# A change to a kernel

A Trainium2 kernel in raw Bass for eight cores. Each change is traced through the code before it is run; then its result is given, and at the end why.

## The inputs

From the reference program:

~~~python
kernel_name = 'mk_hybrid_d1_jaxref_1024_4c5985'
~~~

The reference program's inputs, by name, type and shape, before any split over the cores:

~~~text
L0_attn_a_x: float32 [8, 2048, 1024]
L0_attn_a_w_in: float32 [3072, 1024]
L0_attn_a_b_in: float32 [3072]
L0_attn_a_w_out: float32 [1024, 1024]
L0_attn_a_b_out: float32 [1024]
L0_attn_b_ln_g: float32 [1024]
L0_attn_b_ln_b: float32 [1024]
L0_attn_b_Wq: float32 [1024, 1024]
L0_attn_b_Wkv: float32 [1024, 128]
L0_attn_b_null_kv: float32 [2, 64]
L0_attn_b_null_attn_bias: float32 [16]
L0_attn_b_pb_w0: float32 [1, 1024]
L0_attn_b_pb_b0: float32 [1024]
L0_attn_b_pb_ln0_g: float32 [1024]
L0_attn_b_pb_ln0_b: float32 [1024]
L0_attn_b_pb_w1: float32 [1024, 1024]
L0_attn_b_pb_b1: float32 [1024]
L0_attn_b_pb_ln1_g: float32 [1024]
L0_attn_b_pb_ln1_b: float32 [1024]
L0_attn_b_pb_w2: float32 [1024, 16]
L0_attn_b_pb_b2: float32 [16]
L0_attn_b_Wo: float32 [1024, 1024]
L0_attn_b_out_ln_g: float32 [1024]
L0_attn_b_out_ln_b: float32 [1024]
L0_ffn_gate_W: float32 [1024, 8]
L0_ffn_W1: float32 [8, 1024, 512]
L0_ffn_b1: float32 [8, 512]
L0_ffn_W2: float32 [8, 512, 1024]
L0_ffn_b2: float32 [8, 1024]
L0_ffn_Ws1: float32 [1024, 512]
L0_ffn_bs1: float32 [512]
L0_ffn_Ws2: float32 [512, 1024]
L0_ffn_bs2: float32 [1024]
L0_ffn_route_scale: float32 []
~~~

## The kernel

This version passes the check below. Parts that the changes do not touch are left out, as marked.

~~~python
import contextlib
import numpy as np
import concourse.bass as bass
import concourse.mybir as mybir
from concourse.bass_utils import run_bass_kernel_spmd
F32 = mybir.dt.float32
BF16 = mybir.dt.bfloat16
AF = mybir.ActivationFunctionType
Alu = mybir.AluOpType
AX = mybir.AxisListType.X
NCORES = 8
L = 2048
D = 1024
NLT = 16
NHEAD = 16
DH = 64
# ... lines 17 to 22 stand in the diff
    nc = bass.Bass("TRN2", target_bir_lowering=False)
    def din(name, shape, dtype=F32):
        return nc.dram_tensor(name, shape, dtype, kind="ExternalInput").ap()
    X = din("x", [L, D])
# ... lines 27 to 29 left out
    BoutR = din("b_out_row", [1, D])
# ... lines 31 to 61 left out
    PbB2 = din("pb_b2c", [16, 1])
    PbW0T = din("pb_w0T", [128, 8])
    B0R = din("pb_b0_row", [1, D])
# ... lines 65 to 72 stand in the diff
    WinT_b = dscr("winT_b", [24, 128, 8, 128]).ap()
    WoutT_b = dscr("woutT_b", [8, 128, 1024]).ap()
    W1_b = dscr("w1_b", [8, 128, 4, 8, 128]).ap()
# ... lines 76 to 83 stand in the diff
    stack = contextlib.ExitStack()
    sm = {n: stack.enter_context(nc.semaphore(n)) for n in (
        "a_exp", "a_oproj", "a_pj", "a_pjm", "a_qk", "a_ratio", "a_recip",
# ... lines 87 to 89 left out
        "b_proj", "b_qev", "b_qk", "b_rb", "b_rec", "b_res",
        "b_rstd", "b_sumsq", "b_var", "b_vev", "b_vlog",
        "b_vmm", "b_vones", "b_vrev", "b_wscaled", "c_ones", "c_rs",
# ... lines 93 to 100 stand in the diff
        "ln_trans", "p_center", "p_l0", "p_l1",
        "p_l1_ev", "p_l2", "p_lnst",
        "p_act", "p_dve", "p_pe", "d_aw",
        "p_mask", "p_max", "p_mlog", "p_mrstd", "p_norm", "p_post",
        "p_silu0", "p_silu1", "p_sq", "p_stat", "p_tbl", "p_texp", "p_zero",
        "d_prow",
    )}
    for n in (
        "d_w1", "d_w2", "d_xs",
    ):
        sm[n] = [stack.enter_context(nc.semaphore(f"{n}{i}"))
                 for i in range(3)]
    for n in ("d_ys", "d_yg"):
        sm[n] = [stack.enter_context(nc.semaphore(f"{n}{i}"))
                 for i in range(4)]
    sm["d_x"] = [stack.enter_context(nc.semaphore(f"d_x{i}"))
                 for i in range(4)]
    sm["d_win"] = [stack.enter_context(nc.semaphore(f"d_win{i}"))
                   for i in range(6)]
    sm["d_eb"] = [stack.enter_context(nc.semaphore(f"d_eb{i}r"))
                  for i in range(4)]
    def sbuf(name, shape, dtype):
        return stack.enter_context(nc.sbuf_tensor(name, shape, dtype))
    stream = sbuf("stream", [128, NLT, 1024], F32)
    xnT = sbuf("xnT", [128, 8, 2048], BF16)
    arA = sbuf("arA", [128, 24576], BF16)
    arB = sbuf("arB", [128, 8192], BF16)
    arC = sbuf("arC", [128, 10240], BF16)
    arD = sbuf("arD", [128, 6144], BF16)
# ... lines 130 to 158 left out
        "p (a b) -> p a b", b=4)
    Sa = sbuf("Sa", [128, 2, 64], F32)
    Ra = sbuf("Ra", [128, 2, 64], F32)
# ... lines 162 to 172 stand in the diff
    psB = psB_h.ap()
    psA_bf = psA_h.ap().bitcast(BF16)
    psB_bf = psB_h.ap().bitcast(BF16)
    def cb(ar, off, shape):
        v = ar.ap()[:, off:off + int(np.prod(shape))]
        if len(shape) > 1:
            names = " ".join(f"d{i}" for i in range(len(shape)))
            v = v.rearrange(f"p ({names}) -> p {names}",
                            **{f"d{i}": s for i, s in enumerate(shape)})
        return v
    def cf(ar, off, shape):
        v = ar.ap().bitcast(F32)[:, off // 2:off // 2 + int(np.prod(shape))]
        if len(shape) > 1:
            names = " ".join(f"d{i}" for i in range(len(shape)))
            v = v.rearrange(f"p ({names}) -> p {names}",
                            **{f"d{i}": s for i, s in enumerate(shape)})
        return v
# ... lines 190 to 215 left out
    wring = cb(arC, 0, [6, 8, 128])
    esum = [cf(arC, 6144, [1024]), xn_tok.ap().rearrange(
        "p a c -> p (a c)").bitcast(F32)]
    escr = cb(arD, 0, [1024])
    RhT = cb(arD, 1024, [2, 128])[0:32, :, :]
    hsel = cb(arD, 1280, [16, 128])[0:32, :, :]
    boutR = cb(arD, 3328, [1024])[0:1, :]
    xtok = cb(arA, 0, [16, 1024])
    hsh = cb(arA, 16384, [2, 4, 512])
    ws1 = cb(arB, 0, [4, 8, 128])
# ... lines 226 to 232 stand in the diff
    ysb = cf(arA, 16384, [4, 1024])
    yg = [cf(arD, 0, [1024]), cf(arD, 2048, [1024]), cf(arD, 4096, [1024]),
          cf(arC, 6144, [1024])]
    xnTf = xnT.ap().rearrange("p a c -> p (a c)")
    w1r = [arC.ap()[:, 0:4096], xnTf[:, 0:4096], xnTf[:, 4096:8192]]
    w2r = [arC.ap()[:, 4096:8192], xnTf[:, 8192:12288], xnTf[:, 12288:16384]]
# ... lines 239 to 244 stand in the diff
    rs16 = [cf(arD, 5376 + 32 * i, [16]) for i in range(8)]
    rs8 = [cf(arD, 5632 + 16 * i, [8]) for i in range(3)]
    rcmp8 = cf(arD, 5680, [8, 8])
    rte = cf(arD, 5808, [NTILE])
# ... lines 249 to 254 stand in the diff
    ywork = cf(arD, 0, [1024])
    optT = xnT
    wq = cb(arB, 0, [8, 1024])
    wores = cb(arB, 0, [8, 1024])
    wkk = cb(arC, 0, [8, 128])
    wv = cb(arC, 1024, [8, 64])
    outg_b = cb(arC, 0, [1024])
    outb_b = cb(arC, 1024, [1024])
    kT = cb(arC, 2048, [2048])
    vA = cb(arC, 4096, [16, 128])
    ering = cb(arC, 6144, [3, 2, 512])
# ... lines 266 to 337 left out
    FFN_LN = (1, 3)
    def slot_loads(f, j):
        return f * ((NTILE - j % 3 + 2) // 3) + j // 3 + 1
    def ys_loads(f, i, q=0):
        return f * ((2 * NTILE - i + 3) // 4) + q // 4
    def ln_stats(v, st, lt):
        pa, g = lt % 2, (st - 1) * 16 + lt
        v.bn_stats(bnst[:, 2 * pa, :], stream[:, lt, 0:512])
        v.bn_stats(bnst[:, 2 * pa + 1, :],
                   stream[:, lt, 512:1024]).then_inc(sm["ln_stats"], 1)
# ... lines 348 to 351 left out
    def ln_rstd(a, st, lt):
        pa, g = lt % 2, (st - 1) * 16 + lt
        a.wait_ge(sm["ln_aggr"], g + 1)
        if g >= 2:
            a.wait_ge(sm["ln_norm"], g + 15)
        a.activation(lnscr[:, 4 * pa + 2:4 * pa + 3],
                     lnscr[:, 4 * pa + 1:4 * pa + 2], AF.Ln,
                     bias=eps2b[:] if st == 2 else epsb[:],
                     scale=1.00001 if st == 2 else 1.0
                     ).then_inc(sm["ln_log"], 1)
        a.wait_ge(sm["ln_log"], g + 1)
        a.activation(lnscr[:, 4 * pa + 3:4 * pa + 4],
                     lnscr[:, 4 * pa + 2:4 * pa + 3], AF.Exp,
                     scale=-0.5).then_inc(sm["ln_rstd"], 1)
# ... lines 366 to 369 left out
    def ln_norm(v, st, lt):
        pa, g = lt % 2, (st - 1) * 16 + lt
        v.wait_ge(sm["ln_rstd"], g + 1)
        v.tensor_scalar(xrow(st, lt), stream[:, lt, :],
# ... lines 374 to 376 left out
                        ).then_inc(sm["ln_norm"], 1)
    def ln_transpose(t, st, lt):
        base = 2048 + (lt % 2) * 1024
        t.wait_ge(sm["ln_norm"], st * 16 + lt + 1)
# ... lines 381 to 393 left out
        for i, lt in enumerate(lts):
# ... lines 395 to 398 left out
    def sync_prog(e):
        for dst, src in [(w0T, PbW0T), (posc, PosC),
# ... lines 401 to 406 left out
                         (routef[:], RouteF)]:
            e.dma_start(dst, src).then_inc(sm["d_const"], 16)
        e.wait_ge(sm["p_zero"], 1)
        e.wait_ge(sm["p_dve"], 11)
        for r in range(3):
# ... lines 412 to 429 stand in the diff
            e.dma_start(ebv(g, 0, n),
                        bass.AP(TBLh, (g % 8) * 2 * TW,
# ... lines 432 to 465 stand in the diff
        e.wait_ge(sm["p_zero"], 1)
        for r, src in enumerate([PbW0, B0R, OnesR]):
            e.dma_start(wrow[32 * r:32 * r + 1, :], src
                        ).then_inc(sm["d_cast"], 16)
        for dst, src in [(pbw2[:], PbW2t),
                         (ident[:], Ident), (gatesb[:], GateW),
                         (lnbTb[:], LnB), (nkz, NulKZ), (vnul, VNulP),
                         (flip, Flip), (routeb[:], RouteB)]:
# ... lines 474 to 489 left out
    def gpsimd_attn_a(e):
        e.wait_ge(sm["p_tbl"], 4)
# ... lines 492 to 494 left out
        for j in range(24):
# ... lines 496 to 502 left out
            if j == 11:
                for d_, s_ in [(W1_b, W1t), (Ws1_b, Ws1t), (W2_b, W2t),
                               (Ws2_b, Ws2t)]:
                    e.dma_start(d_, s_).then_inc(sm["d_ffn_cast"], 16)
    def gpsimd_ffn(e, f):
        e.wait_ge(sm["a_res" if f == 0 else "b_res"], 32 if f == 0 else 16)
# ... lines 509 to 550 stand in the diff
                    ).then_inc(sm["d_wq"], 16)
        e.wait_ge(sm["f_w2"], 2 * NTILE)
        e.dma_start(wkk, Wkkt).then_inc(sm["d_wkv"], 16)
        e.dma_start(wv, Wvt).then_inc(sm["d_wkv"], 16)
    def gpsimd_attn_b(e):
# ... lines 556 to 560 left out
        e.dma_start(outg_b, OutLnG.broadcast_to([128, D])
# ... lines 562 to 589 left out
        for lt in range(12, 16):
# ... lines 591 to 596 left out
    def tensor_pos_l0(e, rc, fcs):
        if rc > 1:
            e.wait_ge(sm["p_tbl"], rc - 1)
# ... lines 600 to 643 left out
    def tensor_attn_a(e):
        def job(kind, p, i):
# ... lines 646 to 672 left out
            mm.then_inc(sm["a_pjm"], 1)
        e.wait_ge(sm["ln_copy"], 16)
        e.wait_ge(sm["p_tbl"], 4)
# ... lines 676 to 678 left out
        for v in range(256):
# ... lines 680 to 684 left out
            for mc in range(2):
                for h in range(2):
                    hs = slice(64 * h, 64 * h + 64)
                    mm = e.matmul(abank(2 * v + h)[:, ts(mc, 512)],
# ... lines 689 to 691 left out
                    if mc == 1:
                        mm.then_inc(sm["a_qk"], 1)
# ... lines 694 to 698 left out
        for lt in range(NLT):
            if lt % 4 == 0:
                e.wait_ge(sm["a_pj"], A_INDEX[("spread", 7, lt // 4)] + 1)
            for dc in range(2):
# ... lines 703 to 706 left out
                for pp in range(0 if lt >= 12 else 7, 8):
                    mm = e.matmul(ps, vT[:, pp, ts(lt)],
# ... lines 709 to 711 left out
                if lt >= 12:
                    mm = e.matmul(ps, ones1[:], boutR[0:1, ts(dc, 512)],
                                  start=False, stop=True)
                mm.then_inc(sm["a_oproj"], 1)
    def tensor_ffn(e, f):
        st = FFN_LN[f]
        def gate(lt):
            e.wait_ge(sm["ln_copy"], st * 16 + lt + 1)
            for k in range(8):
                mm = e.matmul(psB[:, ts(lt, 8)], xnT[:, k, ts(lt)],
                              gatesb[:, k, :], start=(k == 0), stop=(k == 7))
            mm.then_inc(sm["f_gl"], 1)
        def shared1(lc):
            for m in range(4):
                if lc > 0:
                    e.wait_ge(sm["f_sgelu"], f * 16 + lc * 4 - 3 + m)
                for k in range(8):
                    mm = e.matmul(psA[:, ts(m, 512)], ws1[:, m, k, :],
                                  xnT[:, k, ts(lc, 512)],
                                  start=(k == 0), stop=(k == 7))
                mm.then_inc(sm["f_sw1"], 1)
        def shared2(lc):
            e.wait_ge(sm["f_sgelu"], f * 16 + lc * 4 + 4)
            for lt in range(4 * lc, 4 * lc + 4):
                if lt >= 2:
                    e.wait_ge(sm["f_sres"], f * 16 + lt - 1)
                for dc in range(2):
# ... lines 739 to 742 left out
                                 ws2[:, hc, ts(dc, 512)],
                                 start=(hc == 0), stop=False)
                    mm = e.matmul(o, g_extT[:, ts(lt)], b2e[:, ts(dc, 512)],
# ... lines 746 to 752 stand in the diff
                o = 2048 + a * 1024
                for k in range(8):
                    mm = e.transpose(psA_bf[:, o + k * 128:o + k * 128 + 128],
                                     xs[:, j % 3, a, ts(k)], ident[:])
                mm.then_inc(sm["f_t"], 1)
        def first(j):
            e.wait_ge(sm["d_w1"][j % 3], slot_loads(f, j) * 16)
            e.wait_ge(sm["f_xt"], 2 * (f * NTILE + j) + 2)
            for m in range(4):
                if j >= 1:
                    e.wait_ge(sm["f_gelu"],
                              4 * (f * NTILE + j - 1) + (m | 1) + 1)
                for k in range(8):
                    o = m * 1024 + k * 128
                    mm = e.matmul(psA[:, ts(m, 256)],
                                  w1r[j % 3][:, o:o + 128], xT[:, j % 2, k, :],
                                  start=(k == 0), stop=(k == 7))
                mm.then_inc(sm["f_w1"], 1)
        def second(j):
            e.wait_ge(sm["d_w2"][j % 3], slot_loads(f, j) * 16)
            e.wait_ge(sm["f_gelu"], 4 * (f * NTILE + j) + 4)
            for a in range(2):
                if j >= 1:
                    e.wait_ge(sm["f_yev"], 2 * (f * NTILE + j - 1) + a + 1)
                for dc in range(2):
                    for hc in range(4):
                        o = hc * 1024 + dc * 512
                        mm = e.matmul(psB[:, a * 1024 + dc * 512:
# ... lines 781 to 784 left out
                mm.then_inc(sm["f_w2"], 1)
        for lt in range(NLT):
# ... lines 787 to 789 left out
        gate(NLT - 1)
        e.wait_ge(sm["d_ws"], (f + 1) * 32)
        shared1(0)
        e.wait_ge(sm["f_m"], f + 1)
# ... lines 794 to 796 left out
        e.matmul(psB[:, 256:384], before, mb, start=True, stop=False)
        e.matmul(psB[:, 256:384], totb, tbefore, start=False, stop=True)
# ... lines 799 to 811 stand in the diff
        for lc in range(2, 4):
            shared1(lc)
# ... lines 814 to 816 left out
        rows(0)
        for j in range(NTILE):
            if j + 1 < NTILE:
                rows(j + 1)
# ... lines 821 to 824 left out
    def tensor_bproj(e, c, i):
# ... lines 826 to 832 left out
        for k in range(8):
            w = wkk[:, k, :] if i == 0 else wq[:, k, ts(i - 1)]
            mm = e.matmul(psA[:, ts(n % 4, 512)], w, xnT[:, k, ts(c, 512)],
                          start=(k == 0), stop=(k == 7))
        mm.then_inc(sm["b_proj"], 1)
    def tensor_bvalues(e, c):
        if c >= 1:
            e.wait_ge(sm["b_vev"], c)
        for j in range(4):
            for k in range(8):
                mm = e.matmul(psB[:, ts(j, 64)], xnT[:, k, ts(4 * c + j)],
                              wv[:, k, :], start=(k == 0), stop=(k == 7))
        mm.then_inc(sm["b_vmm"], 1)
# ... lines 846 to 851 left out
    def tensor_attn_b(e):
        e.wait_ge(sm["f_yev"], 2 * NTILE)
# ... lines 854 to 860 left out
        for k in range(8):
            mm = e.matmul(psB[0:1, 64:128], lnbTb[:, k:k + 1], wv[:, k, :],
                          start=(k == 0), stop=(k == 7))
        mm.then_inc(sm["b_bias_mm"], 1)
# ... lines 865 to 867 left out
        for lt in range(4):
# ... lines 869 to 886 left out
        def scores(g, n, t):
# ... lines 888 to 901 left out
            mm.then_inc(sm["b_qk"], 1)
        def values(g, n, t, r):
# ... lines 904 to 919 left out
            mm.then_inc(sm["b_av"], 1)
# ... lines 921 to 929 left out
        for lt in range(NLT):
# ... lines 931 to 933 left out
            for i in range(8):
                for dc in range(2):
                    mm = e.matmul(ybank(lt)[:, ts(dc, 512)],
# ... lines 937 to 939 left out
            mm.then_inc(sm["b_oproj"], 1)
    def scalar_prog(e):
        for lt in range(NLT):
# ... lines 943 to 947 left out
        e.activation(rcol[:, 2, :], rcol[:, 3, :], AF.Ln, bias=epsb[:],
                     scale=1.0).then_inc(sm["p_act"], 1)
# ... lines 950 to 953 left out
        for rc in range(4):
# ... lines 955 to 963 left out
            if rc == 0:
                e.wait_ge(sm["p_lnst"], 17)
                e.activation(lnb[:, 0, :], lnmv[:, :, 1], AF.Ln, bias=epsb[:],
                             scale=1.0).then_inc(sm["p_act"], 1)
# ... lines 968 to 973 left out
            for lt in range(4 * rc, 4 * rc + 4):
                if lt >= 4:
                    e.wait_ge(sm["ln_trans"], lt - 3)
                e.activation(xrow(0, lt), stream[:, lt, :], AF.Identity,
                             bias=lnb[:, 2, lt:lt + 1],
                             scale=lnb[:, 1, lt:lt + 1]
                             ).then_inc(sm["ln_norm"], 1)
# ... lines 981 to 988 left out
            for fc in range(8):
                e.wait_ge(sm["p_norm"], rc * 8 + fc + 1)
                e.activation(xh1[:, rc % 2, fc, :], h0[:, fc, :], AF.Silu,
                             bias=pbc[:, 5, fc:fc + 1],
                             scale=pbc[:, 4, fc:fc + 1]
# ... lines 994 to 996 left out
        e.activation(tblsb[:, 127:2175], tbl32, AF.Exp, bias=tb16[:, 1:2],
                     scale=1.0).then_inc(sm["p_texp"], 1)
        scalar_attn_a(e)
# ... lines 1000 to 1005 stand in the diff
                     bias=pbb2c[0:16, :], scale=1.0).then_inc(sm["p_tbl"], 1)
    def scalar_pos_silu0(e, rc):
        if rc >= 2:
            e.wait_ge(sm["p_l2"], rc - 1)
        for fc in range(8):
            e.wait_ge(sm["p_l0"], rc * 8 + fc + 1)
            e.activation(xh1[:, rc % 2, fc, :], psA[:, ts(fc % 2, 512)],
                         AF.Silu, bias=pbc[:, 2, fc:fc + 1],
                         scale=pbc[:, 1, fc:fc + 1]
                         ).then_inc(sm["p_silu0"], 1)
    def scalar_attn_a(e):
        for u in range(512):
# ... lines 1018 to 1027 left out
            else:
                if v >= 2:
                    e.wait_ge(sm["a_red"], v - 1)
                e.activation(esum[v % 2], abank(u), AF.Exp, bias=-CSTAB,
                             scale=0.125).then_inc(sm["a_exp"], 1)
    def scalar_ffn(e, f):
        for lt in range(NLT):
            ln_rstd(e, FFN_LN[f], lt)
        e.wait_ge(sm["f_gl"], (f + 1) * 16)
        e.activation(rt[0].rearrange("p a b -> p (a b)"), psB[:, 0:128],
                     AF.Sigmoid).then_inc(sm["f_sig"], 1)
        for lc in range(4):
            for m in range(4):
                e.wait_ge(sm["f_sw1"], f * 16 + lc * 4 + m + 1)
                if lc >= 2:
                    e.wait_ge(sm["f_sw2"], f * 16 + (lc - 2) * 4 + 4)
                e.activation(hsh[:, lc % 2, m, :], psA[:, ts(m, 512)],
                             AF.Gelu, bias=bs1T[:, m:m + 1], scale=1.0
                             ).then_inc(sm["f_sgelu"], 1)
        e.wait_ge(sm["f_b1"], f + 1)
        for j in range(NTILE):
            for m in range(4):
                e.wait_ge(sm["f_w1"], 4 * (f * NTILE + j) + (m | 1) + 1)
# ... lines 1051 to 1057 stand in the diff
            ln_rstd(e, 2, lt)
        e.wait_ge(sm["b_bias_ev"], 1)
        for c in range(4):
            for i in range(1, 9):
# ... lines 1062 to 1065 left out
                e.activation(qT[:, i - 1, ts(c, 512)], psA[:, ts(n % 4, 512)],
                             AF.Identity, bias=bqk[:, i - 1:i], scale=1.0
# ... lines 1068 to 1080 left out
        for g in range(NGEN):
            p = g % 8
            for n, t, r in slots(g):
# ... lines 1084 to 1090 left out
                else:
# ... lines 1092 to 1094 left out
                    e.activation(ering[:, r % 3, :, a:512],
                                 sbank(n)[:, :, a:512], AF.Exp, bias=-CSTAB,
                                 scale=0.125).then_inc(sm["b_exp"], 1)
# ... lines 1098 to 1100 left out
        def rstd(lt):
            e.wait_ge(sm["b_var"], 2 * lt + 2)
            e.activation(onrm[:, lt, 3:4], onrm[:, lt, 2:3], AF.Ln,
                         bias=epsb[:], scale=1.0).then_inc(sm["b_vlog"], 1)
            e.wait_ge(sm["b_vlog"], lt + 1)
            e.activation(onrm[:, lt, 2:3], onrm[:, lt, 3:4], AF.Exp,
                         scale=-0.5).then_inc(sm["b_rstd"], 1)
        for lt in range(NLT):
# ... lines 1109 to 1111 left out
            e.activation(biased[:, 0:1024], ybank(lt), AF.Identity,
                         scale=1.0 / 1024.0, accum_out=onrm[:, lt, 0:1]
# ... lines 1114 to 1121 left out
        rstd(NLT - 1)
    def vector_prog(e):
        for t, val in [(ones1, 1.0), (onesc, 1.0), (cm8, -CSTAB),
# ... lines 1125 to 1131 stand in the diff
        e.tensor_copy(rs_b[:], psB[:, 0:1]).then_inc(sm["c_rs"], 1)
        b0T = pbc[:, 0, :]
        e.tensor_tensor(pco[:, 0, :], w0T, w0T, Alu.mult)
# ... lines 1135 to 1139 left out
        e.tensor_reduce(pcs[:, 0:5], pco, axis=AX, op=Alu.add
# ... lines 1141 to 1150 left out
        e.tensor_scalar(rcol[:, 1, :], posc, pc5[:, 0:1], pc5[:, 5:6],
                        op0=Alu.mult, op1=Alu.add).then_inc(sm["p_dve"], 1)
# ... lines 1153 to 1157 left out
        e.tensor_scalar(rcol[:, 1, :], rcol[:, 2, :], pc5[:, 2:3], None,
                        op0=Alu.add).then_inc(sm["p_dve"], 1)
        e.wait_ge(sm["p_dve"], 7)
        e.tensor_tensor(rcol[:, 3, :], rcol[:, 1, :], rcol[:, 5, :],
                        Alu.subtract).then_inc(sm["p_dve"], 1)
# ... lines 1163 to 1174 left out
        for lt in range(NLT):
# ... lines 1176 to 1188 left out
        e.wait_ge(sm["p_tbl"], 4)
# ... lines 1190 to 1195 left out
        e.tensor_scalar(tb16[:, 3:4], tb16[:, 2:3], tb16[:, 1:2], -CSTAB,
                        op0=Alu.add, op1=Alu.add).then_inc(sm["p_max"], 1)
# ... lines 1198 to 1203 left out
        for lt in range(NLT):
# ... lines 1205 to 1247 left out
    def vector_attn_a(e):
# ... lines 1249 to 1273 left out
        for v in range(256):
# ... lines 1275 to 1279 left out
            e.tensor_reduce(Sa[:, p % 2, col:col + 1], esum[v % 2],
                            axis=AX, op=Alu.add).then_inc(sm["a_red"], 1)
            if v % 32 == 31:
                sa, ra = Sa[:, p % 2, :], Ra[:, p % 2, :]
                e.wait_ge(sm["a_red"], v + 1)
                e.tensor_tensor(sa[:, 0:32], sa[:, 0:32], sa[:, 32:64],
                                Alu.add).then_inc(sm["a_sum"], 1)
# ... lines 1287 to 1294 left out
        for n in range(32):
            ps = (psA, psB)[n % 6 // 4][:, ts(n % 6 % 4, 512)]
            dst = stream[:, n // 2, ts(n % 2, 512)]
            e.wait_ge(sm["a_oproj"], n + 1)
            e.scalar_tensor_tensor(dst, ps, 1.0, dst, op0=Alu.mult,
                                   op1=Alu.add).then_inc(sm["a_res"], 1)
        e.wait_ge(sm["a_res"], 32)
    def vector_route(e, f):
# ... lines 1303 to 1309 stand in the diff
            e.wait_ge(sm["f_rt"], n[0])
        def over8(x):
            return x.unsqueeze(2).broadcast_to([128, 16, 8])
        def over16(x):
            return x.unsqueeze(1).broadcast_to([128, 16, 8])
        e.wait_ge(sm["f_sig"], f + 1)
        done(e.tensor_scalar(sc, sg, rs_b[:, 0:1], None, op0=Alu.mult))
        done(e.tensor_reduce(m1, sc, axis=AX, op=Alu.max))
        done(e.tensor_tensor(eq, sc, over8(m1), Alu.is_equal))
        done(e.tensor_tensor(cd, eq, over16(em8), Alu.mult))
        done(e.tensor_reduce(a1, cd, axis=AX, op=Alu.min))
# ... lines 1321 to 1323 left out
        done(e.tensor_reduce(m2, sc2, axis=AX, op=Alu.max))
        done(e.tensor_tensor(eq, sc2, over8(m2), Alu.is_equal))
        done(e.tensor_tensor(cd, eq, over16(em8), Alu.mult))
        done(e.tensor_reduce(a2, cd, axis=AX, op=Alu.min))
        done(e.tensor_tensor(oh2, over16(em8), over8(a2), Alu.is_equal))
        e.tensor_tensor(mb.rearrange("p (a b) -> p a b", a=16), oh1, oh2,
                        Alu.add).then_inc(sm["f_m"], 1)
        e.tensor_tensor(tot, m1, m2, Alu.add).then_inc(sm["f_gsum"], 1)
        e.wait_ge(sm["f_tot"], f + 1)
        e.tensor_copy(totb, psB[:, 128:256]).then_inc(sm["f_totb"], 1)
        e.wait_ge(sm["f_gsum"], f + 1)
        done(e.reciprocal(inv, tot))
        e.wait_ge(sm["f_rank"], f + 1)
        done(e.tensor_tensor(
            rcmp8, psB[:, 384:392].unsqueeze(2).broadcast_to([128, 8, 8]),
            bnd.unsqueeze(1).broadcast_to([128, 8, 8]), Alu.is_gt))
        done(e.tensor_reduce(nt, rcmp8, axis=AX, op=Alu.add))
        done(e.tensor_tensor(rcmp8, low, nt.unsqueeze(1)
                             .broadcast_to([128, 8, 8]), Alu.mult))
        done(e.tensor_reduce(base, rcmp8, axis=AX, op=Alu.add))
        e.tensor_tensor(incl, base, nt, Alu.add)
        done(e.scalar_tensor_tensor(
            pos, over16(base), 256.0,
            psB[:, 256:384].rearrange("p (a b) -> p a b", a=16),
            op0=Alu.mult, op1=Alu.add))
        e.tensor_tensor(eq, oh1, pos, Alu.mult)
# ... lines 1350 to 1358 stand in the diff
        done(e.tensor_tensor(eq, oh2, over8(gwt[:, 1, :]), Alu.mult))
# ... lines 1360 to 1375 stand in the diff
        done(e.tensor_tensor(
            rb1, roh.unsqueeze(2).broadcast_to([128, NTILE, 4, 8]),
            b1T[:].rearrange("p (e m) -> p m e", m=4).unsqueeze(1)
# ... lines 1379 to 1385 stand in the diff
        e.wait_ge(sm["f_gtr"], f + 1)
        e.tensor_copy(g_extT, psB_bf[0:9, 2048:4096]
                      ).then_inc(sm["f_gext"], 1)
        for lt in range(NLT):
            e.wait_ge(sm["f_sw2"], f * 16 + lt + 1)
            for dc in range(2):
                o = stream[:, lt, ts(dc, 512)]
# ... lines 1393 to 1397 left out
        def rows(j):
            for a in range(2):
                e.wait_ge(sm["f_t"], 2 * (f * NTILE + j) + a + 1)
                if j >= 2:
                    e.wait_ge(sm["f_w1"], 4 * (f * NTILE + j - 2) + 4)
                e.tensor_copy(xT[:, j % 2, :, ts(a)],
                              psA_bf[:, 2048 + a * 1024:3072 + a * 1024]
                              .rearrange("p (k c) -> p k c", k=8)
                              ).then_inc(sm["f_xt"], 1)
        def results(j):
            for a in range(2):
                q = 2 * j + a
                e.wait_ge(sm["f_w2"], 2 * (f * NTILE + j) + a + 1)
                if f * 4 + q >= 4:
                    e.wait_ge(sm["d_ys"][q % 4], ys_loads(f, q % 4, q) * 16)
                e.tensor_copy(ysb[:, q % 4, :],
                              psB[:, a * 1024:a * 1024 + 1024]
                              ).then_inc(sm["f_yev"], 1)
# ... lines 1416 to 1422 left out
    def vector_combine(e, f, lt):
        for c in range(2):
            i = 2 * lt + c
            e.wait_ge(sm["d_yg"][i % 4], (f * 8 + i // 4 + 1) * 16)
            if c == 1:
                e.wait_ge(sm["f_first"], f * 16 + lt + 1)
# ... lines 1429 to 1431 left out
            op.then_inc(sm["f_first" if c == 0 else "f_res"], 1)
    def vector_bkv(e, c, step):
        if step == 0:
            e.wait_ge(sm["b_proj"], c * 9 + 1)
            e.tensor_scalar(
# ... lines 1437 to 1439 left out
                bqk[:, 8:9], None, op0=Alu.add).then_inc(sm["b_kev"], 1)
# ... lines 1441 to 1443 left out
            e.tensor_tensor(vtmp,
                            psB[:, 0:256].rearrange("p (a d) -> p a d", a=4),
                            bass.AP(bvb, 0, [[64, 128], [0, 4], [1, 64]]),
                            Alu.add).then_inc(sm["b_vev"], 1)
# ... lines 1448 to 1452 left out
    def vector_attn_b(e):
        e.memset(vA[:, :, 64:128], 1.0).then_inc(sm["b_vones"], 1)
        vector_combine(e, 0, 0)
        e.wait_ge(sm["f_res"], 1)
# ... lines 1457 to 1467 left out
        for lt in range(NLT):
            ln_norm(e, 2, lt)
            if lt + 1 < NLT:
                vector_combine(e, 0, lt + 1)
                e.wait_ge(sm["f_res"], lt + 2)
# ... lines 1473 to 1530 left out
        for lt in range(NLT):
# ... lines 1532 to 1544 left out
            e.scalar_tensor_tensor(stream[:, lt, :], yw, onrm[:, lt, 2:3],
                                   stream[:, lt, :], op0=Alu.mult,
                                   op1=Alu.add).then_inc(sm["b_res"], 1)
# ... lines 1548 to 1555 left out
def _host_prep(inputs):
# ... lines 1557 to 1584 left out
        np.concatenate([b2, bs2.reshape(1, D)], axis=0))
# ... lines 1586 to 1594 left out
        np.concatenate([Wk, Wk], axis=1).reshape(8, 128, 128)
# ... lines 1596 to 1627 left out
    d["pos_col"] = np.ascontiguousarray(
        np.arange(L, dtype=f).reshape(16, 128).T)
    d["ones_row"] = np.ones((1, D), f)
    d["pb_b0_row"] = gi("L0_attn_b_pb_b0").reshape(1, D)
# ... lines 1632 to 1635 left out
        hs[1, qt, qt, 64:128] = 1.0
    d["headsel"] = np.ascontiguousarray(hs.reshape(32, 2048))
    i8, i128 = np.arange(8), np.arange(128)
# ... lines 1639 to 1652 stand in the diff
    shared = _host_prep(inputs)
    x = np.asarray(inputs["L0_attn_a_x"], np.float32)
    nc = build_nc()
    in_maps = []
    for core in range(NCORES):
# ... lines 1658 to 1661 left out
    return np.stack([res.results[c]["out"] for c in range(NCORES)], axis=0)
~~~

## The check

Each version is built for the chip and then run in the instruction-level simulator with its race detector on. The run must end, and the outputs must be finite and agree with the reference within bounds. A version can fail by a data race, a semaphore race, a deadlock, NaN or inf, wrong values, a read of memory that it has not written, or a refusal by the build. The simulator fills memory that was never written with NaN and refuses most reads of bytes that still belong to an earlier tile. The race detector takes semaphore waits and drains, with what follows from them, as order. Queue order serves between TensorE's matmuls and transposes, except in the row-tile case below; on another engine it does not order a compute instruction's write after an earlier compute instruction's read, whatever the distance. It also counts as data races, when nothing orders them, two engines on one PSUM bank and 32-partition quadrant, reads included; two matmuls from different row tiles of one tiling mode into one bank and quadrant; and two Pool instructions in which different Q7 cores both read or both write the same 16 partitions, the cores being counted from each operand's start partition. A wait on an engine's compute instruction covers its earlier compute instructions. Most reads of SBUF or PSUM bytes last written under another tensor's name are refused, padding included.

## Change 1, to the kernel above

~~~diff
--- before.py
+++ after.py
@@ -17,6 +17,9 @@
 CSTAB = 8.0
 TW = 2176
 NTILE = 4096 // 256 + 7
+NCOL = 2 * NTILE
+TILE = [8 * (k % 3) + k // 3 for k in range(NTILE)]
+NYS = 4096 + 128 * NCOL
 def ts(i, n=128):
     return slice(i * n, (i + 1) * n)
 def build_nc():
@@ -65,8 +68,8 @@
     PosC = din("pos_col", [128, 16])
     Ident = din("ident", [128, 128])
     HeadSel = din("headsel", [32, 2048])
-    RouteF = din("route_f", [128, 112])
-    RouteB = din("route_b", [128, 392])
+    RouteF = din("route_f", [128, 230])
+    RouteB = din("route_b", [128, 536])
     OUT = nc.dram_tensor("out", [L, D], F32, kind="ExternalOutput").ap()
     def dscr(name, shape, dtype=BF16):
         return nc.dram_tensor(name, shape, dtype, kind="Internal")
@@ -76,8 +79,8 @@
     W2_b = dscr("w2_b", [8, 128, 4, 1024]).ap()
     Ws1_b = dscr("ws1_b", [128, 4, 8, 128]).ap()
     Ws2_b = dscr("ws2_b", [128, 4, 1024]).ap()
-    XS = dscr("xs", [NTILE * 256, D]).ap()
-    YS = dscr("ys", [NTILE * 256, D], F32).ap()
+    XN = dscr("xn", [L, D]).ap()
+    YS = dscr("ys", [NYS, D], F32).ap()
     TBLh = dscr("tbl", [NHEAD, TW])
     TBL = TBLh.ap()
     NBh = dscr("nullb", [NHEAD, 1], F32)
@@ -93,8 +96,8 @@
         "d_cast", "d_const", "d_eb0",
         "d_ffn_cast", "d_nb", "d_out", "d_outln",
         "d_pbw1", "d_tbl", "d_wkv", "d_wo", "d_wq",
-        "d_b2", "d_scat", "d_ws", "d_zero", "f_b1", "f_first", "f_gb",
-        "f_gelu", "f_gext", "f_gl", "f_gsum", "f_gtr", "f_m", "f_pos", "f_rank",
+        "d_b2", "d_xn", "d_ws", "f_oh", "f_map", "f_xidx", "f_b1", "f_first", "f_gb",
+        "f_gelu", "f_gext", "f_gl", "f_gsum", "f_gtr", "f_m", "f_rank",
         "f_res", "f_rt", "f_sgelu", "f_sig", "f_sres", "f_sw1", "f_sw2",
         "f_t", "f_tot", "f_totb", "f_w1", "f_w2", "f_widx", "f_xt", "f_yev",
         "ln_aggr", "ln_copy", "ln_log", "ln_norm", "ln_rstd", "ln_stats",
@@ -162,11 +165,10 @@
     bqk = sbuf("bqk", [128, 9], F32)
     gwt = sbuf("gwt", [128, 2, 16], F32)
     gext = sbuf("gext", [128, 16, 9], BF16)
-    posu = sbuf("posu", [128, 2, 16], mybir.dt.uint32)
     widx = sbuf("widx", [128, NTILE], mybir.dt.uint32)
     b1all = sbuf("b1all", [128, NTILE, 4], F32)
-    routef = sbuf("routef", [128, 112], F32)
-    routeb = sbuf("routeb", [128, 392], BF16)
+    routef = sbuf("routef", [128, 230], F32)
+    routeb = sbuf("routeb", [128, 536], BF16)
     psA_h = stack.enter_context(nc.psum_tensor("psA", [128, 2048], F32))
     psB_h = stack.enter_context(nc.psum_tensor("psB", [128, 2048], F32))
     psA = psA_h.ap()
@@ -226,7 +228,10 @@
     ws2 = cb(arB, 4096, [4, 1024])
     g_extT = cb(arD, 0, [2048])[0:9, :]
     b2e = cb(arD, 2048, [1024])[0:9, :]
-    zrow = cb(arC, 8192, [1024])
+    xidx = arC.ap().bitcast(mybir.dt.uint32)[:, 4096:4096 + NCOL]
+    yidx = arC.ap().bitcast(mybir.dt.uint32)[:, 4160:4160 + NCOL]
+    ohx = cb(arA, 7680, [32, 3, NCOL])
+    ohb = cb(arA, 12288, [32, 128])
     xs = cb(arA, 0, [3, 2, 1024])
     xT = cb(arA, 6144, [2, 8, 256])
     hd = cb(arA, 10240, [2, 4, 256])
@@ -239,6 +244,10 @@
     em8, bnd = routef[:, 0:8], routef[:, 8:16]
     low = routef[:, 16:80].rearrange("p (a b) -> p a b", a=8)
     tno, pidx, eno = routef[:, 80:103], routef[:, 103:104], routef[:, 104:112]
+    pidx1, padx = routef[:, 112:113], routef[:, 113:114]
+    pady = routef[:, 184:184 + NCOL]
+    skipc, colno = routef[:, 115:115 + NTILE], routef[:, 138:138 + NCOL]
+    iota, ltno = routeb[:, 392:520], routeb[:, 520:536]
     before, tbefore = routeb[:, 0:128], routeb[:, 128:256]
     esel, ones128 = routeb[:, 256:264], routeb[:, 264:392]
     rt = [cf(arD, 3072 + 256 * i, [16, 8]) for i in range(9)]
@@ -249,6 +258,12 @@
     rcmpt = cf(arD, 3072, [NTILE, 8])
     rb1 = cf(arD, 3072, [NTILE, 4, 8])
     roh = cf(arD, 4608, [NTILE, 8])
+    p12 = cf(arD, 5376 + 32 * 6, [32])
+    phi = cf(arD, 4976, [32])
+    plow = cb(arD, 5040, [32])
+    rsk, rwi = (cf(arD, 3456 + 64 * i, [NTILE]) for i in range(2))
+    rmap = cf(arD, 3456, [3, NCOL])
+    rno, rtk, rxi, ryi = (cf(arD, 3072 + 96 * i, [NCOL]) for i in range(4))
     mb = cb(arD, 5864, [128])
     totb = cb(arD, 5992, [128])
     qT = cb(arA, 0, [8, 2048])
@@ -412,18 +427,18 @@
             e.dma_start(prow[32 * r:32 * r + 1, :],
                         rowst[16 * r:16 * r + 16, :]
                         ).then_inc(sm["d_prow"], 16)
-        e.wait_ge(sm["p_tbl"], 1)
-        e.dma_start(XS.rearrange("(n p) c -> p n c", p=128),
-                    zrow.unsqueeze(1).broadcast_to([128, NTILE * 2, 1024])
-                    ).then_inc(sm["d_zero"], 16)
         sync_ffn(e, 0)
         e.wait_ge(sm["d_tbl"], 16)
         for i in range(4):
             e.wait_ge(sm["d_ys"][i], ys_loads(1, i) * 16)
+        for i in range(4):
+            sync_results(e, 0, i)
         e.dma_start(arA.ap()[:, EBASE:EBASE + 8192].rearrange(
             "p (h x) -> p h x", h=16),
             bass.AP(TBLh, 0, [[1, 128], [TW, 16], [1, 512]])
             ).then_inc(sm["d_eb0"], 16)
+        for i in range(4, 2 * NLT):
+            sync_results(e, 0, i)
         for g in range(8, NGEN):
             n = EBN[g // 8]
             e.wait_ge(sm["b_mul"], TILE0[eb_last(g) + 1])
@@ -432,34 +447,26 @@
                                 [[1, 128], [TW, 2], [1, n]])
                         ).then_inc(sm["d_eb"][g % 4], 16)
         sync_ffn(e, 1)
-        for lt in range(NLT):
-            e.wait_ge(sm["f_res"], 16 + lt + 1)
-            e.dma_start(OUT[ts(lt), :], stream[:, lt, :]
-                        ).then_inc(sm["d_out"], 16)
+        for i in range(4):
+            e.wait_ge(sm["d_ys"][i], ys_loads(2, i) * 16)
+        for i in range(2 * NLT):
+            sync_results(e, 1, i)
         e.wait_ge(sm["d_out"], NLT * 16)
     def sync_ffn(e, f):
         e.wait_ge(sm["a_res" if f == 0 else "b_res"], 32 if f == 0 else 16)
         e.wait_ge(sm["d_ffn_cast"], 64)
         e.dma_start(ws1, Ws1_b).then_inc(sm["d_ws"], 16)
         e.dma_start(ws2, Ws2_b).then_inc(sm["d_ws"], 16)
-        e.wait_ge(sm["d_scat"], (f + 1) * 512)
-        def load(j):
-            if j >= 3:
-                e.wait_ge(sm["f_t"], 2 * (f * NTILE + j - 3) + 2)
-            e.dma_start(xs[:, j % 3, :, :], XS[ts(j, 256), :].rearrange(
-                "(a p) c -> p a c", p=128)).then_inc(sm["d_xs"][j % 3], 16)
-        for j in range(3):
-            load(j)
-        for j in range(NTILE + 1):
-            if j + 3 < NTILE:
-                load(j + 3)
-            if j == 0:
-                continue
-            for a in range(2):
-                q = 2 * (j - 1) + a
-                e.wait_ge(sm["f_yev"], f * NTILE * 2 + q + 1)
-                e.dma_start(YS[ts(q), :], ysb[:, q % 4, :]
-                            ).then_inc(sm["d_ys"][q % 4], 16)
+        for lt in range(NLT):
+            e.wait_ge(sm["ln_norm"], FFN_LN[f] * 16 + lt + 1)
+            e.dma_start(XN[ts(lt), :], xtok[:, lt, :]
+                        ).then_inc(sm["d_xn"], 16)
+    def sync_results(e, f, i):
+        if i >= 4:
+            e.wait_ge(sm["f_res"], f * 16 + (i - 4) // 2 + 1)
+        e.dma_start(yg[i % 4],
+                    YS[0:4096, :].rearrange("(l p c) d -> l p c d", p=128, c=2)
+                    [i // 2, :, i % 2, :]).then_inc(sm["d_yg"][i % 4], 16)
     def gpsimd_prog(e):
         e.memset(wrow, 0.0)
         e.memset(prow, 0.0).then_inc(sm["p_zero"], 1)
@@ -509,42 +516,62 @@
         e.dma_start(b2e, B2E).then_inc(sm["d_b2"], 16)
         e.wait_ge(sm["d_ffn_cast"], 64)
         e.wait_ge(sm["f_widx"], f + 1)
-        def weights(j):
-            if j >= 3:
-                e.wait_ge(sm["f_w1"], 4 * (f * NTILE + j - 3) + 4)
-            elif j >= 1:
-                e.wait_ge(sm["f_sw1"], (f + 1) * 16)
-            at = bass.IndirectOffsetOnAxis(ap=widx[:, j:j + 1], axis=0)
-            e.indirect_dma_start(w1r[j % 3], None, W1_b.rearrange(
-                "e p m k c -> (e p) (m k c)"), at
-                ).then_inc(sm["d_w1"][j % 3], 16)
-            if j >= 3:
-                e.wait_ge(sm["f_w2"], 2 * (f * NTILE + j - 3) + 2)
-            e.indirect_dma_start(w2r[j % 3], None, W2_b.rearrange(
-                "e p h c -> (e p) (h c)"), at
-                ).then_inc(sm["d_w2"][j % 3], 16)
-        weights(0)
-        e.wait_ge(sm["d_zero"], 16)
-        for lt in range(NLT):
-            for c in range(2):
-                e.indirect_dma_start(
-                    XS, bass.IndirectOffsetOnAxis(ap=posu[:, c, lt:lt + 1],
-                                                  axis=0),
-                    xtok[:, lt, :], None).then_inc(sm["d_scat"], 16)
-        for j in range(1, NTILE):
-            weights(j)
+        def at(idx, c):
+            return bass.IndirectOffsetOnAxis(ap=idx[:, c:c + 1], axis=0)
+        def weights1(k):
+            if k >= 3:
+                e.wait_ge(sm["f_w1"], 4 * (f * NTILE + k - 3) + 4)
+            e.indirect_dma_start(w1r[k % 3], None, W1_b.rearrange(
+                "e p m k c -> (e p) (m k c)"), at(widx, TILE[k]),
+                bounds_check=lim[0], oob_is_err=False
+                ).then_inc(sm["d_w1"][k % 3], 16)
+        def weights2(k):
+            if k >= 3:
+                e.wait_ge(sm["f_w2"], 2 * (f * NTILE + k - 3) + 2)
+            e.indirect_dma_start(w2r[k % 3], None, W2_b.rearrange(
+                "e p h c -> (e p) (h c)"), at(widx, TILE[k]),
+                bounds_check=lim[0], oob_is_err=False
+                ).then_inc(sm["d_w2"][k % 3], 16)
+        def rows(k):
+            if k >= 3:
+                e.wait_ge(sm["f_t"], 2 * (f * NTILE + k - 3) + 2)
+            for a in range(2):
+                e.indirect_dma_start(xs[:, k % 3, a, :], None, XN,
+                                     at(xidx, 2 * TILE[k] + a),
+                                     bounds_check=lim[1], oob_is_err=False
+                                     ).then_inc(sm["d_xs"][k % 3], 16)
+        def results(k):
+            for a in range(2):
+                q = 2 * k + a
+                e.wait_ge(sm["f_yev"], f * NTILE * 2 + q + 1)
+                e.indirect_dma_start(YS, at(yidx, 2 * TILE[k] + a),
+                                     ysb[:, q % 4, :], None,
+                                     bounds_check=lim[2], oob_is_err=False
+                                     ).then_inc(sm["d_ys"][q % 4], 16)
+        lim = [e.to_reg(n) for n in (1023, L - 1, NYS - 1)]
+        weights1(0)
+        weights2(0)
+        e.wait_ge(sm["d_xn"], (f + 1) * 256)
+        e.wait_ge(sm["f_xidx"], f + 1)
+        for k in range(3):
+            rows(k)
+        e.wait_ge(sm["f_sw1"], (f + 1) * 16)
+        for k in (1, 2):
+            weights1(k)
+            weights2(k)
+        rows(3)
+        for k in range(NTILE):
+            if k + 4 < NTILE:
+                rows(k + 4)
+            if k + 3 < NTILE:
+                weights1(k + 3)
+            if k >= 1:
+                results(k - 1)
+                if k + 2 < NTILE:
+                    weights2(k + 2)
+        results(NTILE - 1)
         if f == 0:
             gpsimd_bweights(e)
-        for i in range(4):
-            e.wait_ge(sm["d_ys"][i], ys_loads(f + 1, i) * 16)
-        for i in range(2 * NLT):
-            lt, c = i // 2, i % 2
-            if i >= 4:
-                e.wait_ge(sm["f_res"], f * 16 + (i - 4) // 2 + 1)
-            e.indirect_dma_start(
-                yg[i % 4], None, YS,
-                bass.IndirectOffsetOnAxis(ap=posu[:, c, lt:lt + 1], axis=0)
-                ).then_inc(sm["d_yg"][i % 4], 16)
     def gpsimd_bweights(e):
         e.wait_ge(sm["f_sw2"], 16)
         e.dma_start(wq, Wqm.rearrange("a p c -> p a c")
@@ -746,7 +773,7 @@
                                   start=False, stop=True)
                 mm.then_inc(sm["f_sw2"], 1)
         def rows(j):
-            e.wait_ge(sm["d_xs"][j % 3], slot_loads(f, j) * 16)
+            e.wait_ge(sm["d_xs"][j % 3], slot_loads(f, j) * 32)
             for a in range(2):
                 if j >= 1:
                     e.wait_ge(sm["f_xt"], 2 * (f * NTILE + j - 1) + a + 1)
@@ -799,13 +826,20 @@
         e.matmul(psB[:, 384:392], totb, esel, start=True, stop=True
                  ).then_inc(sm["f_rank"], 1)
         shared1(1)
+        e.wait_ge(sm["f_oh"], f + 1)
+        for g in [*range(16, 32), *range(16)]:
+            n = 3 if g >= 16 else 2
+            mm = e.matmul(psB[:, 512:512 + n * NCOL], ohb[:, g, :],
+                          ohx[:, g, 0:n, :].rearrange("p a c -> p (a c)"),
+                          start=(g == 16), stop=(g == 15))
+        mm.then_inc(sm["f_map"], 1)
         e.wait_ge(sm["f_gb"], f + 1)
         for lt in range(NLT):
             mm = e.transpose(psB_bf[0:9, 2048 + lt * 128:2176 + lt * 128],
                              gext[:, lt, :], ident[:])
         mm.then_inc(sm["f_gtr"], 1)
         e.wait_ge(sm["f_gext"], f + 1)
-        e.wait_ge(sm["f_widx"], f + 1)
+        e.wait_ge(sm["f_xidx"], f + 1)
         e.wait_ge(sm["d_b2"], (f + 1) * 16)
         shared2(0)
         shared2(1)
@@ -1000,6 +1034,10 @@
         scalar_ffn(e, 0)
         scalar_attn_b(e)
         scalar_ffn(e, 1)
+        for lt in range(NLT):
+            e.wait_ge(sm["f_res"], 16 + lt + 1)
+            e.dma_start(OUT[ts(lt), :], stream[:, lt, :]
+                        ).then_inc(sm["d_out"], 16)
     def scalar_pos_table(e, rc):
         e.wait_ge(sm["p_l2"], rc + 1)
         e.activation(tbl32[:, ts(rc, 512)], psA[0:16, 0:512], AF.Identity,
@@ -1051,7 +1089,7 @@
                 if j >= 2:
                     e.wait_ge(sm["f_w2"], 2 * (f * NTILE + j - 2) + 2)
                 e.activation(hd[:, j % 2, m, :], psA[:, ts(m, 256)], AF.Gelu,
-                             bias=b1all[:, j, m:m + 1], scale=1.0
+                             bias=b1all[:, TILE[j], m:m + 1], scale=1.0
                              ).then_inc(sm["f_gelu"], 1)
     def scalar_attn_b(e):
         for lt in range(4):
@@ -1125,7 +1163,6 @@
                        (epsb, 1e-5), (eps2b, 1e-10)]:
             e.memset(t[:], val)
         e.wait_ge(sm["d_const"], 17 * 16)
-        e.memset(zrow, 0.0)
         e.memset(gext[:, :, 8:9], 1.0)
         e.memset(ones1f[:], 1.0).then_inc(sm["c_ones"], 1)
         e.wait_ge(sm["p_pe"], 1)
@@ -1303,7 +1340,7 @@
         sg, sc, eq, oh1, sc2, cd, oh2, ga, pos = rt
         m1, a1, m2, a2, tot, inv, p1, p2 = rs16
         nt, base, incl = rs8
-        n = [f * 28]
+        n = [f * 36]
         def done(op):
             op.then_inc(sm["f_rt"], 1)
             n[0] += 1
@@ -1350,9 +1387,39 @@
         done(e.tensor_tensor(cd, oh2, pos, Alu.mult))
         e.tensor_reduce(p1, eq, axis=AX, op=Alu.add)
         done(e.tensor_reduce(p2, cd, axis=AX, op=Alu.add))
-        e.tensor_copy(posu[:, 0, :], p1)
-        e.tensor_copy(posu[:, 1, :], p2).then_inc(sm["f_pos"], 1)
-        e.wait_ge(sm["f_pos"], f + 1)
+        done(e.tensor_scalar(phi, p12, 1.0 / 128.0, -63.5 / 128.0,
+                             op0=Alu.mult, op1=Alu.add))
+        done(e.tensor_scalar(phi, phi, 12582912.0, 12582912.0,
+                             op0=Alu.add, op1=Alu.subtract))
+        e.scalar_tensor_tensor(plow, phi, -128.0, p12, op0=Alu.mult,
+                               op1=Alu.add)
+        e.wait_ge(sm["d_xn"], (f + 1) * 256)
+        done(e.tensor_tensor(
+            ohx[:, :, 2, :], phi.unsqueeze(2).broadcast_to([128, 32, NCOL]),
+            colno.unsqueeze(1).broadcast_to([128, 32, NCOL]), Alu.is_equal))
+        e.tensor_tensor(ohb, plow.unsqueeze(2).broadcast_to([128, 32, 128]),
+                        iota.unsqueeze(1).broadcast_to([128, 32, 128]),
+                        Alu.is_equal)
+        e.tensor_scalar(ohx[:, :, 0, :], ohx[:, :, 2, :], pidx1, None,
+                        op0=Alu.mult)
+        for c in range(2):
+            i = e.tensor_tensor(
+                ohx[:, ts(c, 16), 1, :], ohx[:, ts(c, 16), 2, :],
+                ltno.unsqueeze(2).broadcast_to([128, 16, NCOL]), Alu.mult)
+        i.then_inc(sm["f_oh"], 1)
+        done(e.tensor_tensor(
+            rcmpt, incl.unsqueeze(1).broadcast_to([128, NTILE, 8]),
+            tno.unsqueeze(2).broadcast_to([128, NTILE, 8]), Alu.is_le))
+        done(e.tensor_reduce(rte, rcmpt, axis=AX, op=Alu.add))
+        done(e.tensor_scalar(rte, rte, 7.0, None, op0=Alu.min))
+        e.memset(rsk[:, 0:1], 0.0)
+        e.tensor_scalar(rwi, rte, 128.0, pidx, op0=Alu.mult, op1=Alu.add)
+        done(e.tensor_tensor(rsk[:, 1:NTILE], rte[:, 1:NTILE],
+                             rte[:, 0:NTILE - 1], Alu.is_equal))
+        done(e.tensor_tensor(rsk, rsk, skipc, Alu.mult))
+        e.tensor_tensor(widx[:], rwi, rsk, Alu.add
+                        ).then_inc(sm["f_widx"], 1)
+        e.wait_ge(sm["f_widx"], f + 1)
         e.tensor_tensor(gwt[:, 0, :], m1, inv, Alu.mult)
         done(e.tensor_tensor(gwt[:, 1, :], m2, inv, Alu.mult))
         e.tensor_tensor(ga, oh1, over8(gwt[:, 0, :]), Alu.mult)
@@ -1360,16 +1427,22 @@
         e.tensor_tensor(gext[:, :, 0:8], ga, eq, Alu.add
                         ).then_inc(sm["f_gb"], 1)
         e.wait_ge(sm["f_gb"], f + 1)
-        done(e.tensor_tensor(
-            rcmpt, incl.unsqueeze(1).broadcast_to([128, NTILE, 8]),
-            tno.unsqueeze(2).broadcast_to([128, NTILE, 8]), Alu.is_le))
-        done(e.tensor_reduce(rte, rcmpt, axis=AX, op=Alu.add))
-        done(e.tensor_scalar(rte, rte, 7.0, None, op0=Alu.min))
-        done(e.tensor_scalar(cd.rearrange("p a b -> p (a b)")[:, 0:NTILE],
-                             rte, 128.0, pidx, op0=Alu.mult, op1=Alu.add))
-        e.tensor_copy(widx[:], cd.rearrange("p a b -> p (a b)")[:, 0:NTILE]
-                      ).then_inc(sm["f_widx"], 1)
-        e.wait_ge(sm["f_widx"], f + 1)
+        e.wait_ge(sm["f_map"], f + 1)
+        done(e.tensor_copy(rmap.rearrange("p a c -> p (a c)"),
+                           psB[:, 512:512 + 3 * NCOL]))
+        mp, ml, mc = (rmap[:, i, :] for i in range(3))
+        e.tensor_scalar(rno, mp, 0.0, None, op0=Alu.is_equal)
+        done(e.scalar_tensor_tensor(rtk, ml, 128.0, mp, op0=Alu.mult,
+                                    op1=Alu.add))
+        e.scalar_tensor_tensor(rxi, rno, padx, rtk, op0=Alu.mult, op1=Alu.add)
+        e.tensor_tensor(rno, rno, pady, Alu.mult)
+        done(e.scalar_tensor_tensor(ryi, rtk, 2.0, mc, op0=Alu.mult,
+                                    op1=Alu.add))
+        e.tensor_scalar(xidx, rxi, -1.0, None, op0=Alu.add)
+        done(e.tensor_tensor(ryi, ryi, rno, Alu.add))
+        e.tensor_scalar(yidx, ryi, -2.0, None, op0=Alu.add
+                        ).then_inc(sm["f_xidx"], 1)
+        e.wait_ge(sm["f_xidx"], f + 1)
         done(e.tensor_tensor(
             roh, rte.unsqueeze(2).broadcast_to([128, NTILE, 8]),
             eno.unsqueeze(1).broadcast_to([128, NTILE, 8]), Alu.is_equal))
@@ -1379,7 +1452,7 @@
             .broadcast_to([128, NTILE, 4, 8]), Alu.mult))
         e.tensor_reduce(b1all[:], rb1, axis=AX, op=Alu.add
                         ).then_inc(sm["f_b1"], 1)
-        assert n[0] == f * 28 + 28, n
+        assert n[0] == f * 36 + 36, n
     def vector_ffn(e, f):
         ln_vector(e, FFN_LN[f], list(range(NLT)))
         vector_route(e, f)
@@ -1639,14 +1712,23 @@
     row = np.concatenate([i8 - 8, 256 * i8,
                           (i8[:, None] > i8[None, :]).reshape(64),
                           np.arange(NTILE)]).astype(f)
+    kept = i128 % 8 == i128 // 8 // 2
+    place = np.stack([i128, i128 + 1, np.where(kept, i128, 4096 + i128) + 1,
+                      0 * i128], axis=1)
+    nowhere = (np.where(kept, 4096, 16384) + i128)[:, None] + (
+        128 * np.arange(NCOL)[None, :]) + 2
+    more = np.array([k not in (0, 8, 16) for k in range(NTILE)])
+    skip = 1024 * more[None, :] * ~kept[:, None]
+    rows = np.tile(np.arange(NCOL), (128, 1))
     d["route_f"] = np.ascontiguousarray(np.concatenate(
-        [np.tile(row, (128, 1)), i128.reshape(128, 1).astype(f),
-         np.tile(i8.astype(f), (128, 1))], axis=1))
+        [np.tile(row, (128, 1)), place[:, 0:1], np.tile(i8, (128, 1)),
+         place[:, 1:4], skip, rows, nowhere], axis=1).astype(f))
     t, ex = i128 // 8, i128 % 8
     d["route_b"] = np.ascontiguousarray(np.concatenate(
         [i128[:, None] < i128[None, :],
          (t[:, None] < t[None, :]) & (ex[:, None] == ex[None, :]),
-         ex[:, None] == i8[None, :], np.ones((128, 128), bool)],
+         ex[:, None] == i8[None, :], np.ones((128, 128), bool),
+         np.tile(i128, (128, 1)), np.tile(np.arange(16), (128, 1))],
         axis=1).astype(f))
     return d
 def kernel(**inputs):
~~~

### Trace

1. Hunks in order.
- Constants: NCOL = 46, TILE permutes 23 tiles, NYS = 9984. RouteF widens to 230, RouteB to 536.
- DRAM: XS is replaced by XN [2048,1024]; YS grows to NYS rows.
- Semaphores: `d_xn`, `f_oh`, `f_map`, `f_xidx` come in; `d_scat`, `d_zero`, `f_pos` go. `posu` goes.
- Views: `xidx`, `yidx` in arC; `ohx`, `ohb` in arA; new routef/routeb columns; `p12`, `phi`, `plow`, `rsk`, `rwi`, `rmap`, `rno`, `rtk`, `rxi`, `ryi` in arD.
- sync: no zero fill; stores xtok to XN; `sync_results` loads yg.
- gpsimd: gathers weights and xs rows, scatters results to YS.
- tensor: `rows` waits for 32 per load; 32 map matmuls go into psB[:, 512:650].
- scalar: OUT stores, and `b1all[:, TILE[j]]`.
- vector: zrow memset removed, `vector_route` rewritten, the count goes from 28 to 36.
- host: new constants.

2. Constants. The columns of route_f are 103 (row), 103 (pidx), 104–111 (i8), 112–114 (place), 115–137 (skip), 138–183 (rows), 184–229 (nowhere), 230 in all. `pidx1` is 112, `padx` 113, `pady` 184; they match the slices. route_b is 128+128+8+128+128+16 = 536, with iota at 392 and ltno at 520. TILE runs 0, 8, 16, 1, 9, 17, …, 22, 7, 15, each tile once.

3. Does the index arithmetic land right? For p = 127, (127−63.5)/128 = 0.496 rounds to 0; p = 128 gives 0.504, which rounds to 1. `plow` is 0..127, exact in bf16. The map sums p+1, lt and c. `rtk` = 128·lt + p + 1, so `xidx` = token and `yidx` = 2·token + c, which `sync_results` reads back as "(l p c) d". Empty rows: xidx is i or 4096+i (over L−1, skipped); yidx is 4096+i+128·col, at most 9983 = NYS−1, or above 16384. Values agree.

4. Skipped rows of xs hold old xtok bytes or an earlier load's rows, finite and written through arA. Skipped weights hold the same expert's data: slot k%3 carries consecutive tiles of one run, and tiles 0, 8, 16 are never skipped. The index rises by 1024, past 1023. No unwritten read shows.

5. Overlays in arA: ohx is 7680..12096, ohb 12288..16384, both over xtok rows 7–15. Vector writes them after "e.wait_ge(sm["d_xn"], (f + 1) * 256)", 16 stores of 16 each. The transposes that read xtok come before `f_sig`. xT (6144..10240) and hd (10240..12288) overlap ohx, but Vector waits for `f_map` before its row copies, and hd follows `f_w1`. Closed.

6. arC: xidx is 8192..8284 and yidx 8320..8412, beyond w2r[0], which ends at 8192. The later `ering` reaches 9216, but `d_ys`, waited by sync, precedes yg, combine and attention.

7. PSUM: the map takes 138 fp32 of psB's second bank. It starts at g = 16 with all three planes; g = 0..15 then add to two planes, the third keeping its sums. The gext transposes use columns 1024 up. Tensor goes into `shared2` after `f_xidx`, after the rmap read. The lines giving shared2's output are left out.

8. Deadlock? gpsimd at k = 0 does rows(4), waiting f_t of tile 1, issued by tensor at j = 0; weights1(3) waits first(0). At k = 1, results(0) precedes weights2(3). Vector's q = 4 needs d_ys[0] at 16, given at k = 1. The last trip, k = 22, issues results(21), then results(22). ys_loads(1, i) is 12, 12, 11, 11, 46 in all. sync_results waits f_res up to 14 for f = 0, supplied by combine before the bias loads matter. No cycle in the printed lines.

9. Count in `vector_route`: four old `done` calls removed; added are two for phi, one for ohx, five up to rsk, and four after the map. 28 − 4 + 12 = 36. The assert holds.

10. arD lifetimes: rcmpt 3072..3440, rsk 3456..3502, rwi 3520..3566, over dead sg and sc. phi and plow (4976..5072) lie in ga, written only after `f_widx`, whose wait covers ohb's read. rmap (3456..3732) lies over sc and eq after `f_gb`. rno..ryi are 3072..3452, clear of rmap. roh ends at 4976. These close by waits.

11. Same-engine hazards one instruction apart: is every rewritten operand waited for? After "done(e.scalar_tensor_tensor(rtk, ...))" come "e.scalar_tensor_tensor(rxi, rno, padx, rtk, ...)", reading rno (3072..3164), and directly "e.tensor_tensor(rno, rno, pady, Alu.mult)", writing the same 46 words. The rxi instruction has no increment and no wait follows it. The next wait is the one inside `done` for ryi, after the write of rno was issued. The `done` for rtk precedes the read, so it orders only rno's first write and rtk. On VectorE the check gives no credit to queue order for a write after an earlier read, and the Trainium skill's Vector page says the engine's pipeline drain is not a substitute for a semaphore on same-engine dependences (it measures read-after-write). Nothing orders this pair.

12. Other pairs: "done(e.tensor_tensor(rsk, rsk, skipc, ...))" follows a `done`; ryi in place follows a `done`; the in-place phi ops are each `done`. `xidx` reads rxi with the ryi `done` between. Only rno lacks a wait.

13. SBUF grows by 472 + 288 − 128 bytes per partition; a total cannot be formed from the printed lines. The scalar OUT stores wait on f_res, and sync still waits on `d_out`.

14. Weighing: indices, counts, overlays and waits across engines hold. The unwaited overwrite of rno after rxi's read is on every schedule, in the first FFN pass. The values would probably still be right, so the forecast is a data race reported by the detector.

Verdict before the run: it fails with a data race (chance of passing: 13 in 100).

### Result

The version passed the check. It also gave the right result on a Trainium2 chip.

## Why change 1 passed

A near version failed with a data race:

~~~text
RaceCondition: Single-core race (core 0)
WRITE(arA) without proper synchronization with prior op READ(arA) that updates d_xn to 128, but this WRITE only waited on d_xn >= 0. The prior op is SDMA packets on HWDGE queue of SP (qSPDynamicHW) engines 0,1,2,3,4,5,6,7,8,9,10,11,12,13,14,15 (#29 on engine 0).
Prior Instruction I-20142 :  SP DMACopy out=[dt.bfloat16@xn_set+917504:[[1024, 128], [1, 1024]]] in=[dt.bfloat16@arA_set+7168:[[24576, 128], [1, 1024]]] queue=qSPDynamicHW mode=Copy oob_is_err=True cce_op=AluOpType.bypass single_packet=False ant_dge_precooked=True  update:S[d_xn]+=16
[cut]
~~~

From that version to this one (the hunks that bear on the fault; 7 others are left out):

~~~diff
--- before.py
+++ after.py
@@ -1393,4 +1394,5 @@
         e.scalar_tensor_tensor(plow, phi, -128.0, p12, op0=Alu.mult,
                                op1=Alu.add)
+        e.wait_ge(sm["d_xn"], (f + 1) * 256)
         done(e.tensor_tensor(
             ohx[:, :, 2, :], phi.unsqueeze(2).broadcast_to([128, 32, NCOL]),
~~~

The riskiest new access is Vector's write of `ohx`, `cb(arA, 7680, [32, 3, NCOL])`, elements 7680 to 12096 of arA. It overlays xtok rows 7 to 11, and `ohb` overlays rows 12 to 15, while SP's stores to XN still read those rows. The version holds because `e.wait_ge(sm["d_xn"], (f + 1) * 256)` stands before the first `ohx` write, and 16 stores of 16 make 256.

The near version lacked that line. The message names SP's I-20142, which reads arA from 7168, stores to xn from 917504 = 896 × 1024 (lt = 7) and brings d_xn to 128. The write had waited only on d_xn >= 0. Elements 7680 to 8192 are common, so the `ohx` write is likely the unnamed one.

The deciding rule, from the skill page on DMA, is that only the full semaphore count means that the data has moved. Program order on Vector says nothing about a DMA.

The run reported no race for the `rno` pair. The printed check gives Vector's queue order no credit for a write after a read, so run and rule differ there, and no run shows why. The Vector page says that the next op does not start until the pipe empties, but also that an op which is not held starts earlier; by its rule the `rno` write is not held, since every operand of the pair starts at partition 0, so the page does not settle the order. It measured stale data only for read-after-write. The chip result was right.

The trace in hindsight. The forecast was wrong at step 11, and step 14 rested the verdict on it. Step 11 took `e.scalar_tensor_tensor(rxi, rno, padx, rtk, ...)` followed by `e.tensor_tensor(rno, rno, pady, Alu.mult)` as a race. The pair is real and no wait stands between the two, and the printed check does state the rule that was applied; the passing run shows that this rule did not catch the pair. The Vector page gave no support: its measurement is of a read after a write, as step 11 itself noted in brackets, so the cited evidence did not reach a write after a read. Step 11 should have kept the chip's order apart from the checker's rule, and step 14 should not have let this one pair decide.

Step 5 did visit the place that decides, with the right line and count. The counts rechecked in steps 2, 3, 6, 8, 9, 10 and 13 hold. The passing version contains the pair that step 11 blamed.

To carry over. When a change overlays a new Vector output on a buffer that DMAs are still reading, check that the writer waits for the full count of all those DMAs before its first write. For a same-engine write after a read, do not cite a read-after-write measurement as proof of a race.
